# A change to a kernel

A Trainium2 kernel in raw Bass. Each change is traced through the code before it is run; then its result is given, and at the end why.

## The inputs

The reference program's inputs, by name, type and shape:

~~~text
L0_attn_x: float32 [1, 4096, 256]
L0_attn_rms_w: float32 [256]
L0_attn_W_in: float32 [256, 1024]
L0_attn_conv_w: float32 [512, 1, 4]
L0_attn_conv_b: float32 [512]
L0_attn_W_x: float32 [512, 544]
L0_attn_W_dt: float32 [512, 512]
L0_attn_A_log: float32 [512, 16]
L0_attn_W_out: float32 [512, 256]
L0_ffn_w1: float32 [8, 256, 704]
L0_ffn_w3: float32 [8, 256, 704]
L0_ffn_w2: float32 [8, 704, 256]
~~~

## The kernel

This version passes the check below. Parts that the changes do not touch are left out, as marked.

~~~python
import concourse.bass as bass
from concourse import mybir
from contextlib import ExitStack
f32 = mybir.dt.float32
bf16 = mybir.dt.bfloat16
ALU = mybir.AluOpType
ACT = mybir.ActivationFunctionType
def mamba_moe_layer(nc, x, rms_w, W_in, conv_w, conv_b, W_x, W_dt, A_log, W_out, w1, w3, w2, out):
    T, D = x.shape[1], x.shape[2]
    DI, N = A_log.shape
    TAPS = conv_w.shape[2]
    E, _, FF = w1.shape
    P = 128
    TC = T // E
    NT = TC // P
    KD = D // P
    ND = DI // P
    HALO = TAPS - 1
    NG = 2
    GPD = N // NG
    Q = ND * GPD
    NS = Q * NG
    RING = 4
    HC = 4
    LAG = 3
    AHEAD = 3
    SG = 4
    SQ = SG // NG
    DVE_BU = tuple(q for q in range(Q) if q % GPD in (0, 2, 4, 6, 7))
    POOL_BU = tuple(q for q in range(Q) if q not in DVE_BU)
    FT = FF // P
    FR = FF - FT * P
    W = 2 * N
    assert FR * 2 == P and Q % RING == 0 and Q % HC == 0 and TC == 512 and GPD * NG == N and N % SG == 0
    EPS = 1e-5
    ctx = ExitStack()
    with ctx:
        def sb(name, shape, dt=f32):
            return ctx.enter_context(nc.sbuf_tensor(name, shape, dt))
        def pb(name):
            return ctx.enter_context(nc.psum_tensor(name, [P, TC], f32))
        def sem(name):
            return ctx.enter_context(nc.semaphore(name))
# ... lines 44 to 53 left out
        xin = sb("xin", [P, NT, D])
        xT = sb("xT", [P, KD, TC])
        xpre = sb("xpre", [P, ND, HALO + TC])
        hb = sb("hb", [P, FT + 1, TC])
        x1 = sb("x1", [P, NT, D])
        xn2 = xin
        bc_s = hb[0:W, FT, :]
        w_a = sb("w_a", [P, KD * 2 * DI])
        wbc = sb("wbc", [P, ND, W])
        wout = sb("wout", [P, ND, D])
        cdiag = sb("cdiag", [P, ND, TAPS - 1, P])
        w13 = sb("w13", [P, KD, 2, FT * P])
        w13t = sb("w13t", [P, KD, P])
        w2s = sb("w2s", [P, FT + 1, D])
        ident = sb("ident", [P, P])
        a_neg = sb("a_neg", [P, ND, N])
        cw = sb("cw", [P, ND, TAPS])
        cb = sb("cb", [P, ND])
        rw = sb("rw", [P, KD])
        state = sb("state", [P, Q, NG])
        bn = sb("bn", [P, NT, 6])
# ... lines 75 to 81 left out
        taken = sb("taken", [1, 1])
        win = w_a[:, :].rearrange("p (k n) -> p k n", k=KD)
        wc = w_a[:, :].rearrange("p (k n) -> p k n", k=ND)
        win_kept = nc.dram_tensor("win_kept", [P, KD * 2 * DI], f32, kind="Internal")
        wc_kept = nc.dram_tensor("wc_kept", [P, ND * DI], f32, kind="Internal")
        bc_kept = nc.dram_tensor("bc_kept", [W, TC], f32, kind="Internal")
        wx_ld = hb[:, :, :].rearrange("p a b -> p (a b)")[:, 0:ND * (DI + W)].rearrange("p (k n) -> p k n", k=ND)
        wxT = ring[:, :, :, :].rearrange("p r g t -> p (r g) t")[:, 0:ND, :]
        wdt_ld = ring[:, :, :, :].rearrange("p r g t -> p (r g) t")[:, ND:2 * ND, :]
        ubank = pb("ubank")
        ybank = pb("ybank")
        ebank = [pb("ebank0"), pb("ebank1")]
        gbank = [pb(f"gbank{b}") for b in range(4)]
        NB = len(gbank)
        PLAN = [
            (0, "front", "XT", 0, 1.2), (2, "front", "IN", 0, 3.1), (2, "front", "IN", 1, 3.3), (3, "front", "IN", 2, 4.1),
            (3, "front", "IN", 3, 4.3), (4, "back", "YT", 3, 6.4), (5, "front", "CV", 0, 7.2), (6, "front", "CV", 1, 8.2),
            (7, "back", "M", 0, 8.4), (8, "back", "M", 1, 9.3), (9, "front", "CV", 2, 10.2), (10, "front", "CV", 3, 11.2),
            (12, "front", "RES", 0, 14.0), (12, "scan", "YT", 0, 15.3), (13, "front", "RES", 1, 14.1), (13, "front", "RES", 2, 15.0),
            (14, "front", "RES", 3, 15.2), (14, "back", "OXT", 0, 15.4), (15, "front", "BC", 0, 17.2), (16, "back", "GATE", 0, 17.3),
            (16, "back", "GATE", 1, 17.4), (17, "back", "GATE", 2, 18.2), (17, "back", "GATE", 3, 18.4), (18, "back", "GATE", 4, 19.2),
            (18, "back", "TAIL", 0, 23.4), (19, "back", "UP", 0, 21.3), (20, "scan", "YT", 1, 21.4), (20, "back", "UP", 1, 22.2),
            (21, "back", "UP", 2, 22.4), (21, "back", "UP", 3, 23.2), (22, "back", "UP", 4, 23.3), (22, "front", "DT", 0, 24.3),
            (23, "front", "DT", 1, 26.2), (24, "front", "DT", 2, 28.2), (25, "back", "DOWN", 0, 28.4), (27, "back", "DOWN", 1, 30.2),
            (28, "scan", "YT", 2, 30.3), (29, "front", "DT", 3, 32.3)]
        BANKS = {"XT": KD, "OXT": KD}
        USES = [(name, k * BANKS.get(name, 1) + j) for _, _, name, k, _ in PLAN for j in range(BANKS.get(name, 1))]
        PART = {(name, k): part for _, part, name, k, _ in PLAN}
        BANK, USED, out_at = {}, [[] for _ in range(NB)], [0.0] * NB
        for at, _, name, k, until in PLAN:
            for j in range(BANKS.get(name, 1)):
                b = min(range(NB), key=lambda b: out_at[b])
                use = (name, k * BANKS.get(name, 1) + j)
                BANK[use], out_at[b] = b, until
                USED[b].append(use)
        full = [sem(f"full{b}") for b in range(NB)]
        free = [sem(f"free{b}") for b in range(NB)]
        def known(i):
            return isinstance(i, int)
        def has_front(i):
            return not known(i) or i < E - 1
        def has_scan(i):
            return not known(i) or 0 <= i < E
        def has_back(i):
            return not known(i) or i >= 1
        def has_next(i):
            return not known(i) or i < E - 2
        def there(use, i):
            name, k = use
            part = PART[name, k // BANKS.get(name, 1)]
            return {"scan": has_scan, "back": has_back, "front": has_front}[part](i)
        def uses_of(b, i, before=None):
            uses = USED[b] if before is None else USED[b][:before]
            return sum(there(use, i) for use in uses)
        lacking = [2 * len(USED[b]) - uses_of(b, -1) - uses_of(b, 0) for b in range(NB)]
        def nth(i, name, k):
            b = BANK[name, k]
            p = USED[b].index((name, k))
            if known(i):
                return b, lacking[b] + sum(uses_of(b, j) for j in range(-1, i)) + uses_of(b, i, p) + 1
            return b, (i + 1) * len(USED[b]) + p + 1
        def wait_full(e, i, name, k):
            b, n = nth(i, name, k)
            e.wait_ge(full[b], n)
            return gbank[b]
        def wait_read(e, i, name, k):
            b, n = nth(i, name, k)
            e.wait_ge(free[b], n)
        def wait_read_before(e, i, name, k, to):
            if BANK[name, k] != BANK[to]:
                wait_read(e, i, name, k)
        def wait_free(e, i, name, k):
            b, n = nth(i, name, k)
            e.wait_ge(free[b], n - 1)
            return gbank[b]
        def wait_dt(e, c, d):
            wait_read(e, c - 1, "DT", d)
        def filled(ins, name, k):
            ins.then_inc(full[BANK[name, k]], 1)
        def read_out(ins, name, k):
            ins.then_inc(free[BANK[name, k]], 1)
        events = []
        class Event:
            def __init__(self, name, number):
                self.sem, self.number = sem("s_" + name), number
                events.append(self)
            def wait(self, e, c, j=None):
                n = (c + 1) * self.number + (self.number if j is None else j)
                if not known(n) or n > self.number:
                    e.wait_ge(self.sem, n)
            def by(self, ins):
                ins.then_inc(self.sem, 1)
# ... lines 174 to 187 left out
        sr_ok = Event("sr_ok", 1)
        bud_ok = Event("bud_ok", len(DVE_BU))
        bup_ok = Event("bup_ok", len(POOL_BU))
        e_ok = Event("e_ok", NS)
        h_ok = Event("h_ok", NS)
# ... lines 193 to 196 left out
        x1a_ok = Event("x1a_ok", NT)
# ... lines 198 to 200 left out
        xn2_ok = Event("xn2_ok", NT)
        silu_ok = Event("silu_ok", 3)
        def before(tiles, q):
            return sum(t < q for t in tiles)
        def wait_bu(e, c, q):
            if q in POOL_BU:
                bup_ok.wait(e, c, before(POOL_BU, q) + 1)
            else:
                bud_ok.wait(e, c, before(DVE_BU, q) + 1)
        def wait_all_bu(e, c, q):
            bup_ok.wait(e, c, before(POOL_BU, q))
            bud_ok.wait(e, c, before(DVE_BU, q))
        def tile_before(c, q, by):
            return (c, q - by) if q >= by else (c - 1, q - by + Q)
# ... lines 215 to 220 left out
        s_tc = sem("s_tc")
        POOL_CONSTS, DVE_CONSTS = 12, KD + ND * (TAPS - 1)
        spare = (ubank, ybank, *ebank)
        block = ctx.enter_context(nc.Block())
        def rows(t, c):
            return t[0, bass.ds(c * TC, TC), :].rearrange("(b p) d -> p b d", p=P)
        def run(e, table, group=None, first=None, always=False):
            def iteration(i):
                on = {"next": (has_next(i), i + 2), "handed": (not known(i) or i < E, i + 1), "front": (has_front(i), i + 1),
                      "set-up": (known(i) and i == -1, 0), "scan": (has_scan(i), i), "back": (has_back(i), i - 1), "any": (has_front(i) or has_back(i), i + 1)}
                if first and known(i) and i == 0:
                    first(i)
                for q in range(Q):
                    if group and (always or has_scan(i)):
                        group(i, q)
                    for at, part, job in table:
                        if at == q and on[part][0]:
                            job(on[part][1], i)
            for _, part, job in table:
                if part == "next":
                    job(0, -2)
            iteration(-1)
            iteration(0)
            with e.Fori(1, E - 2) as i:
                iteration(i)
            for i in range(E - 2, E + 1):
                iteration(i)
        @block.sync
        def _(e):
            for ev in events:
                e.sem_inc(ev.sem, ev.number)
            for b in range(NB):
                e.sem_inc(full[b], lacking[b])
                e.sem_inc(free[b], lacking[b])
            def load_x(c):
                e.dma_start(xin[:, :, :], rows(x, c)).then_inc(x_in.sem, 16)
            def load_x1(c):
                e.dma_start(x1[:, :, :], rows(x, c)).then_inc(x1_in.sem, 16)
            def load_w13(c):
                for j, w in enumerate((w1, w3)):
                    src = w[bass.ds(c, 1), :, :].rearrange("a (k p) f -> p (a k) f", p=P)
                    e.dma_start(w13[:, :, j, :], src[:, :, 0:FT * P]).then_inc(w13_in.sem, 16)
                    e.dma_start(w13t[:, :, j * FR:(j + 1) * FR], src[:, :, FT * P:FF]).then_inc(w13_in.sem, 16)
            def load_w2(c):
                e.dma_start(w2s[:, 0:FT, :], w2[bass.ds(c, 1), 0:FT * P, :].rearrange("a (k p) d -> p (a k) d", p=P)).then_inc(w2_in.sem, 16)
                e.dma_start(w2s[P - FR:P, FT:FT + 1, :], w2[bass.ds(c, 1), FT * P:FF, :].rearrange("a p d -> p a d")).then_inc(w2_in.sem, 16)
# ... lines 267 to 278 left out
            def load_b(c, g):
                wait_all_bu(e, c - 1, Q - GPD + SQ * (g + 1))
                bc_out.wait(e, c)
                e.dma_start(b_all[:, SG * g:SG * (g + 1), :], bc_kept[SG * g:SG * (g + 1), :].unsqueeze(0).broadcast_to([P, SG, TC])
                            ).then_inc(b_in[g].sem, 16)
            def load_c(c, g):
                ch_ok.wait(e, c - 1, Q - GPD + SQ * (g + 1))
                e.dma_start(c_all[:, SG * g:SG * (g + 1), :], bc_kept[N + SG * g:N + SG * (g + 1), :].unsqueeze(0).broadcast_to([P, SG, TC])
                            ).then_inc(c_in[g].sem, 16)
            def iteration(i):
                if has_scan(i):
                    load_c(i, N // SG - 1)
                if has_front(i):
                    if known(i) and i == -1:
                        wc_in.wait(e, 0)
                        e.dma_start(wc_kept[:, :], w_a[:, :]).then_inc(s_wk, 16)
                        e.wait_ge(s_wk, 32)
                    else:
                        wait_full(e, i, "RES", ND - 1)
                        e.dma_start(w_a[:, :], wc_kept[:, :]).then_inc(wc_in.sem, 16)
                if has_next(i):
                    wait_full(e, i, "XT", KD - 1)
                    if has_back(i):
                        wait_full(e, i, "OXT", KD - 1)
                    load_x(i + 2)
                if has_front(i):
                    wait_read(e, i, "BC", 0)
                    for g in range(N // SG):
                        b_in[g].wait(e, i)
                        c_in[g].wait(e, i)
                    e.dma_start(bc_kept[:, :], bc_s).then_inc(bc_out.sem, 16)
                if has_back(i) and (not known(i) or i < E):
                    wait_full(e, i, "UP", FT - 1)
                    load_w13(i)
                if has_front(i):
                    load_b(i + 1, 0)
                    load_c(i + 1, 0)
                    load_b(i + 1, 1)
                if has_back(i) and (not known(i) or i < E):
                    wait_full(e, i, "DOWN", NT // 2 - 1)
                    load_w2(i)
                if has_next(i):
                    wait_full(e, i, "DT", ND - 1)
                    e.dma_start(w_a[:, :], win_kept[:, :]).then_inc(win_in.sem, 16)
                if has_front(i):
                    load_b(i + 1, 2)
                    load_c(i + 1, 1)
                if has_back(i):
                    wait_read(e, i, "DOWN", NT // 2 - 1)
                    e.dma_start(rows(out, i - 1), x1[:, :, :]).then_inc(stored.sem, 16)
                if has_front(i):
                    load_b(i + 1, 3)
                    load_c(i + 1, 2)
                if has_back(i):
                    stored.wait(e, i - 1)
                    if not known(i) or i < E:
                        load_x1(i)
            e.wait_ge(s_c, KD)
            e.dma_start(win_kept[:, :], w_a[:, :]).then_inc(s_wk, 16)
            for i in range(-1, E + 1):
                iteration(i)
        @block.gpsimd
        def _(e):
            made = [0]
            def step(ins):
                made[0] += 1
                ins.then_inc(s_id, 1)
                e.wait_ge(s_id, made[0])
# ... lines 347 to 358 left out
            def hand_on(c, i):
                if not known(c) or c < E:
                    scales.wait(e, c)
                x1a_ok.wait(e, c - 2)
                kept_ok.by(e.tensor_tensor(kept[:, 1, :, :], kept[:, 0, :, :], zeros, ALU.add))
                kept_ok.wait(e, c, 1)
                if not known(c) or c < E:
                    kept_ok.by(e.tensor_tensor(kept[:, 0, :, :], st[:, 6:8, :], zeros, ALU.add))
            def front(c, i):
                m, v = mv[:, :, 0], mv[:, :, 1]
                stats.wait(e, c)
# ... lines 370 to 378 left out
                scales.by(e.tensor_scalar(st[:, 7, :], st[:, 3, :], 1.0, 1.0, ALU.mult, ALU.add))
            def u_of(d):
                def job(c, i):
                    wait_dt(e, c, d)
                    xs_ok.wait(e, c)
                    ub_ok.wait(e, c - 1, d + 1)
                    u_ok.by(e.tensor_tensor(u[:, d, :], dt_[:, d, :], xs[:, d, :], ALU.mult))
                return job
            def bu(c, q):
                d, n = q // GPD, q % GPD * NG
                u_ok.wait(e, c, d + 1)
                if d == 0:
                    b_in[n // SG].wait(e, c)
                cb, qb = tile_before(c, q, RING)
                ch_ok.wait(e, cb, qb + 1)
                st_ok.wait(e, cb, qb // 2 + 1)
                bup_ok.by(e.tensor_tensor(ring[:, q % RING, :, :], b_all[:, n:n + NG, :],
                                          u[:, d, :].unsqueeze(1).broadcast_to([P, NG, TC]), ALU.mult))
            def group(c, q):
                n = q % GPD * NG
                h_ok.wait(e, c, NG * (q + 1))
                if q < GPD:
                    c_in[n // SG].wait(e, c)
                y_ok.wait(e, c, q + 1 - HC)
                ch_ok.by(e.tensor_tensor(hc[:, q % HC, :, :], ring[:, q % RING, :, :], c_all[:, n:n + NG, :], ALU.mult))
                r = q + AHEAD
                if r < Q and r in POOL_BU:
                    bu(c, r)
                elif r >= Q and r - Q in POOL_BU and has_scan(c + 1):
                    bu(c + 1, r - Q)
            def first(c):
                for q in range(AHEAD):
                    if q in POOL_BU:
                        bu(c, q)
            def back(c, i):
                stats2.wait(e, c)
                xn2_ok.wait(e, c - 1)
                scales2.by(e.tensor_tensor(st2[:, 2, :], mv2[:, :, 0], minus, ALU.mult))
                scales2.by(e.tensor_scalar(st2[:, 0, :], mv2[:, :, 1], 1.0, EPS, ALU.mult, ALU.add))
                scales2.wait(e, c, 2)
                scales2.by(e.tensor_tensor(st2[:, 1, :], st2[:, 0, :], mhalf[:, 0, :], ALU.pow))
                scales2.wait(e, c, 3)
                scales2.by(e.tensor_tensor(st2[:, 3, :], st2[:, 2, :], st2[:, 1, :], ALU.mult))
            table = [(0, "scan", u_of(ND - 1)), (9, "back", back), (21, "handed", hand_on), (22, "next", front),
                     (24, "front", u_of(0)), (26, "front", u_of(1)), (28, "front", u_of(2))]
            run(e, table, group, first=first)
        @block.vector
        def _(e):
            def scale_weights():
                e.wait_ge(s_ld[0], 64)
                win_in.wait(e, 0)
                for k in range(KD):
                    e.tensor_scalar(win[:, k, :], win[:, k, :], rw[:, k:k + 1], None, ALU.mult).then_inc(s_c, 1)
                for d in range(ND):
                    for k in range(TAPS - 1):
                        e.tensor_scalar(cdiag[:, d, k, :], ident[:, :], cw[:, d, k:k + 1], None, ALU.mult).then_inc(s_c, 1)
            def weights_x(c, i):
                e.wait_ge(s_ld[1], 16)
                e.tensor_copy(wbc[:, :, :], wx_ld[:, :, DI:DI + W]).then_inc(s_tc, 1)
                for j in range(ND):
                    e.wait_ge(s_tr, j + 1)
                    e.tensor_copy(wxT[:, j, :], spare[j][:, :]).then_inc(s_tc, 1)
                wait_full(e, i, "RES", ND - 1)
                e.wait_ge(s_wk, 16)
                for k in range(ND):
                    e.wait_ge(s_tr, ND + k + 1)
                    e.tensor_copy(wc[:, k, :], spare[k][:, :]).then_inc(wc_in.sem, 16 // ND)
            def take():
                e.tensor_copy(taken[:, :], ident[0:1, 0:1])
            def row_stats(c, src, tmp, dst, first, second):
                for b in range(NT):
                    last = e.bn_stats(tmp[:, b, :], src[:, b, :])
                first.by(last)
                first.wait(e, c)
                take()
                for b in range(NT):
                    last = e.bn_aggr(dst[:, b, :], tmp[:, b, :])
                second.by(last)
            def x_stats(c, i):
                x_in.wait(e, c)
                stats.wait(e, c - 1)
                scales.wait(e, c - 1)
                row_stats(c, xin, bn, mv, bn_ok, stats)
            def dt_of(d):
                def job(c, i):
                    soft.wait(e, c, 3 * (d + 1))
                    e_ok.wait(e, c - 1, GPD * NG * (d + 1))
                    u_ok.wait(e, c - 1, d + 1)
                    bank = wait_full(e, i, "DT", d)
                    read_out(e.scalar_tensor_tensor(dt_[:, d, :], bank[:, :], 0.0, xpre[:, d, HALO:HALO + TC], ALU.max, ALU.add), "DT", d)
                return job
            def convolved(d):
                def job(c, i):
                    u_ok.wait(e, c - 1, d + 1)
                    bank = wait_full(e, i, "CV", d)
                    read_out(e.scalar_tensor_tensor(xs[:, d, :], xpre[:, d, HALO:HALO + TC], cw[:, d, HALO:TAPS], bank[:, :], ALU.mult, ALU.add),
                             "CV", d)
                return job
            def bu(c, q):
                d, n = q // GPD, q % GPD * NG
                ub_ok.wait(e, c, d + 1)
                if d == 0:
                    b_in[n // SG].wait(e, c)
                cb, qb = tile_before(c, q, RING)
                ch_ok.wait(e, cb, qb + 1)
                st_ok.wait(e, cb, qb // 2 + 1)
                bud_ok.by(e.tensor_tensor(ring[:, q % RING, :, :], b_all[:, n:n + NG, :],
                                          ubank[:, :].unsqueeze(1).broadcast_to([P, NG, TC]), ALU.mult))
            def first(c):
                bu(c, 0)
            def group(c, q):
                wait_bu(e, c, q)
                st_ok.wait(e, c - 1, q // 2 + 1)
                for n in range(NG):
# ... lines 493 to 495 left out
                    h_ok.by(e.tensor_tensor_scan(row, ebank[j % 2][:, :], row, initial=state[:, q, n:n + 1],
                                                 op0=ALU.mult, op1=ALU.add))
                if q + 1 < Q and q + 1 in DVE_BU:
                    bu(c, q + 1)
                elif q + 1 == Q and has_scan(c + 1):
                    bu(c + 1, 0)
            def gated(d):
                def job(c, i):
                    bank = wait_full(e, i, "YT", d)
                    sr_ok.wait(e, c)
                    read_out(e.tensor_tensor(sres[:, d, :], bank[:, :], sres[:, d, :], ALU.mult), "YT", d)
                return job
            def add_rows(name, t, ready):
                def job(c, i):
                    bank = wait_full(e, i, name, t)
                    ready.wait(e, c)
                    two = x1[:, 2 * t:2 * t + 2, :]
                    read_out(e.tensor_tensor(two, two, bank[:, :].rearrange("p (b d) -> p b d", b=2), ALU.add), name, t)
                return job
            def x1_stats(c, i):
                for t in range(NT // 2):
                    wait_read(e, i, "M", t)
                stats2.wait(e, c - 1)
                scales2.wait(e, c - 1)
                row_stats(c, x1, bn2, mv2, bn2_ok, stats2)
            def hidden(f):
                def job(c, i):
                    silu_ok.wait(e, c, 2)
                    bank = wait_full(e, i, "UP", f)
                    read_out(e.tensor_tensor(hb[:, f, :], hb[:, f, :], bank[:, :], ALU.mult), "UP", f)
                return job
            def hidden_tail(c, i):
                silu_ok.wait(e, c, 3)
                bank = wait_full(e, i, "TAIL", 0)
                read_out(e.tensor_tensor(hb[FR:P, FT, :], hb[FR:P, FT, :], bank[FR:P, :], ALU.mult), "TAIL", 0)
            e.wait_ge(s_id, POOL_CONSTS)
            table = [(0, "set-up", lambda c, i: scale_weights()), (14, "set-up", weights_x),
                     (5, "back", gated(ND - 1)), (6, "front", convolved(0)), (7, "front", convolved(1)),
                     (7, "back", add_rows("M", 0, x1a_ok)), (8, "back", add_rows("M", 1, x1a_ok)), (8, "back", x1_stats),
                     (9, "front", convolved(2)), (10, "front", convolved(3)),
                     (14, "scan", gated(0)), (20, "next", x_stats), (20, "scan", gated(1)), (20, "back", hidden(0)),
                     (21, "back", hidden(1)), (21, "back", hidden(2)), (22, "back", hidden(3)), (22, "back", hidden(4)),
                     (22, "back", hidden_tail), (24, "front", dt_of(0)), (25, "front", dt_of(1)), (27, "front", dt_of(2)),
                     (27, "back", add_rows("DOWN", 0, xn2_ok)), (29, "back", add_rows("DOWN", 1, xn2_ok)), (29, "scan", gated(2)),
                     (31, "front", dt_of(ND - 1))]
            run(e, table, group, first=first)
        @block.scalar
        def _(e):
            LOG_EXP = "natural_log_exp_and_others"
            e.preload_act_table_set(LOG_EXP)
            e.wait_ge(s_ld[0], 64)
            e.activation(a_neg[:, :, :], a_neg[:, :, :], ACT.Exp).then_inc(s_ca, 1)
            e.wait_ge(s_ca, 1)
            e.activation(a_neg[:, :, :], a_neg[:, :, :], ACT.Copy, scale=-1.0).then_inc(s_ca, 1)
            e.wait_ge(s_ca, 2)
            e.wait_ge(s_id, POOL_CONSTS)
            def group(c, q):
                d = q // GPD
                wait_dt(e, c, d)
                for n in range(NG):
# ... lines 556 to 558 left out
                    e_ok.by(e.activation(ebank[j % 2][:, :], dt_[:, d, :], ACT.Exp, scale=a_neg[:, d, k:k + 1]))
                if q % 2 == 0 and (q > 0 or not known(c) or c > 0):
                    cs, qs = tile_before(c, q, 2)
                    h_ok.wait(e, cs, NG * (qs + 2))
                    st_ok.by(e.activation(state[:, qs:qs + 2, :], ring[:, qs % RING:qs % RING + 2, :, TC - 1], ACT.Copy))
                if q + 1 < Q and (q + 1) % GPD == 0:
                    u_bank(c, d + 1)
                elif q + 1 == Q and has_scan(c + 1):
                    u_bank(c + 1, 0)
            def u_bank(c, d):
                u_ok.wait(e, c, d + 1)
                bud_ok.wait(e, c, before(DVE_BU, d * GPD))
                ub_ok.by(e.activation(ubank[:, :], u[:, d, :], ACT.Copy))
            def first(c):
                u_bank(c, 0)
            def move(name, k, i, dst, bias=None):
                bank = wait_full(e, i, name, k)
                if bias is None:
                    ins = e.activation(dst, bank[:, :], ACT.Copy)
                else:
                    ins = e.activation(dst, bank[:, :], ACT.Identity, bias=bias)
                read_out(ins, name, k)
            def normal(c, i):
                scales.wait(e, c)
                for b in range(NT):
                    xn_ok.by(e.activation(xin[:, b, :], xin[:, b, :], ACT.Identity,
                                          bias=st[:, 5, b:b + 1], scale=st[:, 2, b:b + 1]))
            def turned(name):
                def job(c, i):
                    for k in range(KD):
                        move(name, k, i, xT[:, k, :])
                return job
            def before_conv(*ds):
                def job(c, i):
                    for d in ds:
                        if not known(c) or c > 0:
                            wait_dt(e, c - 1, d)
                        move("IN", d, i, xpre[:, d, HALO:HALO + TC])
                return job
            def res(*ds):
                def job(c, i):
                    sr_ok.wait(e, c - 1)
                    for d in ds:
                        move("RES", d, i, sres_n[:, d, :])
                return job
            def silus(c, i):
                if not (has_front(i) or has_scan(i)):
                    return
                if has_front(i):
                    wait_read(e, i, "CV", ND - 1)
                    halo_ok.by(e.activation(xpre[:, :, 0:HALO], xpre[:, :, TC:TC + HALO], ACT.Copy))
                e.preload_act_table(ACT.Silu)
# ... lines 611 to 614 left out
                if has_scan(i):
                    wait_read(e, i - 1, "RES", ND - 1)
                    if has_back(i):
                        wait_full(e, i, "M", NT // 2 - 1)
                    sr_ok.by(e.activation(sres[:, :, :], sres_n[:, :, :], ACT.Silu))
                e.preload_act_table_set(LOG_EXP)
            def bc_read(c, i):
                bc_out.wait(e, c - 1)
                bank = wait_full(e, i, "BC", 0)
                read_out(e.activation(bc_s, bank[0:W, :], ACT.Copy), "BC", 0)
            def y_read(d):
                def job(c, i):
                    y_ok.wait(e, c, GPD * (d + 1))
                    if d > 0:
                        wait_full(e, c, "YT", d - 1)
                    elif has_back(c):
                        wait_full(e, c, "YT", ND - 1)
                    yv_ok.by(e.activation(yt[:, :], ybank[:, :], ACT.Copy))
                return job
            def softplus(d):
                def job(c, i):
                    raw, part = wait_full(e, i, "DT", d), xpre[:, d, HALO:HALO + TC]
                    soft.by(e.activation(part, raw[:, :], ACT.Abs))
                    soft.wait(e, c, 3 * d + 1)
                    soft.by(e.activation(part, part, ACT.Exp, scale=-1.0))
                    soft.wait(e, c, 3 * d + 2)
                    soft.by(e.activation(part, part, ACT.Ln, bias=1.0))
                return job
            def residual(c, i):
                x1_in.wait(e, c)
                kept_ok.wait(e, c + 1, 1)
                for b in range(NT):
                    x1a_ok.by(e.activation(x1[:, b, :], x1[:, b, :], ACT.Identity,
                                           bias=kept[:, 1, 0, b:b + 1], scale=kept[:, 1, 1, b:b + 1]))
            def normal2(c, i):
                scales2.wait(e, c)
                for b in range(NT):
                    xn2_ok.by(e.activation(xn2[:, b, :], x1[:, b, :], ACT.Identity,
                                           bias=st2[:, 3, b:b + 1], scale=st2[:, 1, b:b + 1]))
            def gate(*fs):
                def job(c, i):
                    for f in fs:
                        move("GATE", f, i, hb[:, f, :])
                return job
            def tails(c, i):
                bank = wait_full(e, i, "TAIL", 0)
                silu_ok.by(e.activation(hb[FR:P, FT, :], bank[0:FR, :], ACT.Copy))
            def gate_silus(c, i):
                e.preload_act_table(ACT.Silu)
                wait_read(e, i, "GATE", FT - 1)
                silu_ok.by(e.activation(hb[:, 0:FT, :], hb[:, 0:FT, :], ACT.Silu))
                silu_ok.wait(e, c, 1)
                silu_ok.by(e.activation(hb[FR:P, FT, :], hb[FR:P, FT, :], ACT.Silu))
                e.preload_act_table_set(LOG_EXP)
            table = [(1, "front", turned("XT")), (3, "back", y_read(ND - 1)), (3, "front", before_conv(0, 1)),
                     (4, "front", before_conv(2, 3)), (6, "back", residual), (11, "scan", y_read(0)), (12, "back", normal2),
                     (13, "any", silus), (14, "front", res(0, 1)), (15, "front", res(2, 3)), (15, "back", turned("OXT")),
                     (17, "front", bc_read), (17, "back", gate(0, 1)), (18, "back", gate(2, 3)), (19, "scan", y_read(1)),
                     (19, "back", gate(4)), (19, "back", tails), (20, "back", gate_silus), (23, "front", softplus(0)),
                     (25, "front", softplus(1)), (27, "scan", y_read(2)), (27, "front", softplus(2)), (28, "next", normal),
                     (30, "front", softplus(ND - 1))]
            run(e, table, group, first=first)
        @block.tensor
        def _(e):
            def product(out_ap, terms):
                for n, (a, b) in enumerate(terms):
                    last = e.matmul(out_ap, a, b, start=(n == 0), stop=(n == len(terms) - 1))
                return last
            def cols(n):
                return slice(n * P, (n + 1) * P)
            e.wait_ge(s_id, POOL_CONSTS)
            e.wait_ge(s_c, DVE_CONSTS)
            def weights_x(c, i):
                e.wait_ge(s_ld[1], 16)
                for j in range(ND):
                    for k in range(ND):
                        last = e.transpose(spare[j][:, cols(k)], wx_ld[:, k, cols(j)], ident[:, :])
                    last.then_inc(s_tr, 1)
                e.wait_ge(s_ld[2], 16)
                e.wait_ge(s_tc, 1 + ND)
                for k in range(ND):
                    product(spare[k][:, :], [(wxT[:, j, cols(k)], wdt_ld[:, j, :]) for j in range(ND)]).then_inc(s_tr, 1)
                wc_in.wait(e, 0)
                e.wait_ge(s_ld[4], 16)
            def group(i, q):
                c, q = tile_before(i, q, LAG)
                if not has_scan(c):
                    return
                d, k = q // GPD, q % GPD
# ... lines 704 to 706 left out
                for n in range(NG):
                    for b in range(NT):
                        last = e.matmul(ybank[:, cols(b)], hc[:, q % HC, n, cols(b)], ident[:, :], is_transpose=True,
                                        start=(k == 0 and n == 0 and b == 0),
                                        stop=(k == GPD - 1 and n == NG - 1 and b == NT - 1), skip_group_check=True)
                y_ok.by(last)
            def y_turn(d):
                def job(c, i):
                    yv_ok.wait(e, c, d + 1)
                    bank = wait_free(e, i, "YT", d)
                    for b in range(NT):
                        last = e.transpose(bank[:, cols(b)], yt[:, cols(b)], ident[:, :])
                    filled(last, "YT", d)
                return job
            def turn(name, src, done):
                def job(c, i):
                    done.wait(e, c)
                    for k in range(KD):
                        bank = wait_free(e, i, name, k)
                        for b in range(NT):
                            last = e.transpose(bank[:, cols(b)], src[:, b, cols(k)], ident[:, :])
                        filled(last, name, k)
                return job
            def project_in(name, d):
                def job(c, i):
                    if (name, d) == ("IN", 0):
                        win_in.wait(e, c)
                        for k in range(KD):
                            wait_read_before(e, i, "XT", k, ("IN", 0))
                    m = d + (ND if name == "RES" else 0)
                    bank = wait_free(e, i, name, d)
                    filled(product(bank[:, :], [(win[:, k, cols(m)], xT[:, k, :]) for k in range(KD)]), name, d)
                return job
            def convolve(d):
                def job(c, i):
                    wait_read_before(e, i, "IN", d, ("CV", d))
                    bank = wait_free(e, i, "CV", d)
                    filled(product(bank[:, :], [(cdiag[:, d, k, :], xpre[:, d, k:k + TC]) for k in range(TAPS - 1)]), "CV", d)
                return job
            def bc(c, i):
                xs_ok.wait(e, c)
                bank = wait_free(e, i, "BC", 0)
                filled(product(bank[0:W, :], [(wbc[:, k, :], xs[:, k, :]) for k in range(ND)]), "BC", 0)
            def dt_in(d):
                def job(c, i):
                    wc_in.wait(e, c)
                    bank = wait_free(e, i, "DT", d)
                    filled(product(bank[:, :], [(wc[:, k, cols(d)], xs[:, k, :]) for k in range(ND)]), "DT", d)
                return job
            def project(t):
                def job(c, i):
                    wait_read(e, i, "YT", ND - 1)
                    bank = wait_free(e, i, "M", t)
                    for b in range(2):
                        last = product(bank[:, b * D:(b + 1) * D], [(sres[:, k, cols(2 * t + b)], wout[:, k, :]) for k in range(ND)])
                    filled(last, "M", t)
                return job
            def expand(name, f):
                def job(c, i):
                    if (name, f) == ("GATE", 0):
                        w13_in.wait(e, c)
                        for k in range(KD):
                            wait_read_before(e, i, "OXT", k, ("GATE", 0))
                    bank = wait_free(e, i, name, f)
                    filled(product(bank[:, :], [(w13[:, k, int(name == "UP"), cols(f)], xT[:, k, :]) for k in range(KD)]), name, f)
                return job
            def tail(c, i):
                bank = wait_free(e, i, "TAIL", 0)
                filled(product(bank[:, :], [(w13t[:, k, :], xT[:, k, :]) for k in range(KD)]), "TAIL", 0)
            def contract(t):
                def job(c, i):
                    w2_in.wait(e, c)
                    wait_read(e, i, "TAIL", 0)
                    if t == 0:
                        wait_read_before(e, i, "UP", FT - 1, ("DOWN", 0))
                    bank = wait_free(e, i, "DOWN", t)
                    half(bank, 2 * t)
                return job
            def half(bank, b):
                tok = cols(b)
                return product(bank[:, b % 2 * D:(b % 2 + 1) * D], [(hb[:, f, tok], w2s[:, f, :]) for f in range(FT)]
                               + [(hb[FR:P, FT, tok], w2s[FR:P, FT, :])])
            def contract_on(t):
                def job(c, i):
                    filled(half(gbank[nth(i, "DOWN", t)[0]], 2 * t + 1), "DOWN", t)
                return job
            jobs = {"XT": lambda k: turn("XT", xin, xn_ok), "OXT": lambda k: turn("OXT", xn2, xn2_ok), "YT": y_turn,
                    "IN": lambda d: project_in("IN", d), "RES": lambda d: project_in("RES", d), "M": project, "CV": convolve,
                    "GATE": lambda f: expand("GATE", f), "UP": lambda f: expand("UP", f), "TAIL": lambda k: tail,
                    "BC": lambda k: bc, "DT": dt_in, "DOWN": contract}
            table = [(at, part, jobs[name](k)) for at, part, name, k, _ in PLAN]
            table += [(14, "set-up", weights_x), (26, "back", contract_on(0)), (28, "back", contract_on(1))]
            run(e, table, group, always=True)
_INS = ["L0_attn_x", "L0_attn_rms_w", "L0_attn_W_in", "L0_attn_conv_w", "L0_attn_conv_b", "L0_attn_W_x", "L0_attn_W_dt",
        "L0_attn_A_log", "L0_attn_W_out", "L0_ffn_w1", "L0_ffn_w3", "L0_ffn_w2"]
def kernel(**inputs):
    import numpy as _np
    import concourse.bacc as _bacc
    from concourse import mybir as _mybir
    from concourse.bass_utils import run_bass_kernel_spmd as _run
    nc = _bacc.Bacc("TRN2", target_bir_lowering=False, num_devices=1)
    arrays, args = {}, []
    for name in _INS:
        a = _np.ascontiguousarray(inputs[name])
        arrays[f"in_{name}_dram"] = a
        args.append(nc.dram_tensor(f"in_{name}_dram", a.shape, _mybir.dt.from_np(a.dtype), kind="ExternalInput").ap())
    shape = inputs["L0_attn_x"].shape
    args.append(nc.dram_tensor("out_dram", shape, f32, kind="ExternalOutput").ap())
# ... lines 815 to 818 left out
~~~

## The check

Each version is built for the chip and then run in the instruction-level simulator with its race detector on. The run must end, and the outputs must be finite and agree with the reference within bounds. A version can fail by a data race, a semaphore race, a deadlock, NaN or inf, wrong values, a read of memory that it has not written, or a refusal by the build. The simulator fills memory that was never written with NaN and refuses most reads of bytes that still belong to an earlier tile.

## Change 1, to the kernel above

~~~diff
--- before.py
+++ after.py
@@ -94,16 +94,16 @@
         gbank = [pb(f"gbank{b}") for b in range(4)]
         NB = len(gbank)
         PLAN = [
-            (0, "front", "XT", 0, 1.2), (2, "front", "IN", 0, 3.1), (2, "front", "IN", 1, 3.3), (3, "front", "IN", 2, 4.1),
-            (3, "front", "IN", 3, 4.3), (4, "back", "YT", 3, 6.4), (5, "front", "CV", 0, 7.2), (6, "front", "CV", 1, 8.2),
-            (7, "back", "M", 0, 8.4), (8, "back", "M", 1, 9.3), (9, "front", "CV", 2, 10.2), (10, "front", "CV", 3, 11.2),
-            (12, "front", "RES", 0, 14.0), (12, "scan", "YT", 0, 15.3), (13, "front", "RES", 1, 14.1), (13, "front", "RES", 2, 15.0),
-            (14, "front", "RES", 3, 15.2), (14, "back", "OXT", 0, 15.4), (15, "front", "BC", 0, 17.2), (16, "back", "GATE", 0, 17.3),
+            (0, "front", "IN", 0, 1.2), (0, "front", "IN", 1, 1.4), (1, "front", "IN", 2, 2.2), (1, "front", "IN", 3, 2.4),
+            (2, "front", "CV", 0, 4.2), (3, "front", "CV", 1, 5.2), (4, "back", "YT", 3, 5.4), (4, "front", "CV", 2, 6.2),
+            (5, "front", "CV", 3, 7.2), (6, "back", "M", 0, 8.3), (7, "back", "M", 1, 9.3), (10, "front", "RES", 0, 11.2),
+            (10, "front", "RES", 1, 11.4), (11, "front", "RES", 2, 12.2), (11, "front", "RES", 3, 12.4), (12, "scan", "YT", 0, 14.4),
+            (12, "front", "BC", 0, 14.2), (13, "front", "DT", 0, 18.3), (14, "back", "OXT", 0, 15.4), (16, "back", "GATE", 0, 17.2),
             (16, "back", "GATE", 1, 17.4), (17, "back", "GATE", 2, 18.2), (17, "back", "GATE", 3, 18.4), (18, "back", "GATE", 4, 19.2),
-            (18, "back", "TAIL", 0, 23.4), (19, "back", "UP", 0, 21.3), (20, "scan", "YT", 1, 21.4), (20, "back", "UP", 1, 22.2),
-            (21, "back", "UP", 2, 22.4), (21, "back", "UP", 3, 23.2), (22, "back", "UP", 4, 23.3), (22, "front", "DT", 0, 24.3),
-            (23, "front", "DT", 1, 26.2), (24, "front", "DT", 2, 28.2), (25, "back", "DOWN", 0, 28.4), (27, "back", "DOWN", 1, 30.2),
-            (28, "scan", "YT", 2, 30.3), (29, "front", "DT", 3, 32.3)]
+            (18, "back", "TAIL", 0, 23.5), (19, "back", "UP", 0, 21.3), (20, "scan", "YT", 1, 21.5), (20, "back", "UP", 1, 22.2),
+            (21, "back", "UP", 2, 22.4), (21, "back", "UP", 3, 23.2), (22, "back", "UP", 4, 23.4), (23, "front", "DT", 1, 25.3),
+            (24, "front", "DT", 2, 28.2), (25, "back", "DOWN", 0, 28.4), (27, "front", "DT", 3, 32.4), (28, "back", "DOWN", 1, 31.3),
+            (29, "scan", "YT", 2, 31.4), (30, "next", "XT", 0, 31.6)]
         BANKS = {"XT": KD, "OXT": KD}
         USES = [(name, k * BANKS.get(name, 1) + j) for _, _, name, k, _ in PLAN for j in range(BANKS.get(name, 1))]
         PART = {(name, k): part for _, part, name, k, _ in PLAN}
@@ -119,7 +119,7 @@
         def known(i):
             return isinstance(i, int)
         def has_front(i):
-            return not known(i) or i < E - 1
+            return not known(i) or -1 <= i < E - 1
         def has_scan(i):
             return not known(i) or 0 <= i < E
         def has_back(i):
@@ -129,16 +129,16 @@
         def there(use, i):
             name, k = use
             part = PART[name, k // BANKS.get(name, 1)]
-            return {"scan": has_scan, "back": has_back, "front": has_front}[part](i)
+            return {"scan": has_scan, "back": has_back, "front": has_front, "next": has_next}[part](i)
         def uses_of(b, i, before=None):
             uses = USED[b] if before is None else USED[b][:before]
             return sum(there(use, i) for use in uses)
-        lacking = [2 * len(USED[b]) - uses_of(b, -1) - uses_of(b, 0) for b in range(NB)]
+        lacking = [2 * len(USED[b]) - sum(uses_of(b, i) for i in (-2, -1, 0)) for b in range(NB)]
         def nth(i, name, k):
             b = BANK[name, k]
             p = USED[b].index((name, k))
             if known(i):
-                return b, lacking[b] + sum(uses_of(b, j) for j in range(-1, i)) + uses_of(b, i, p) + 1
+                return b, lacking[b] + sum(uses_of(b, j) for j in range(-2, i)) + uses_of(b, i, p) + 1
             return b, (i + 1) * len(USED[b]) + p + 1
         def wait_full(e, i, name, k):
             b, n = nth(i, name, k)
@@ -297,7 +297,7 @@
                         wait_full(e, i, "RES", ND - 1)
                         e.dma_start(w_a[:, :], wc_kept[:, :]).then_inc(wc_in.sem, 16)
                 if has_next(i):
-                    wait_full(e, i, "XT", KD - 1)
+                    wait_full(e, i - 1, "XT", KD - 1)
                     if has_back(i):
                         wait_full(e, i, "OXT", KD - 1)
                     load_x(i + 2)
@@ -420,7 +420,7 @@
                 scales2.wait(e, c, 3)
                 scales2.by(e.tensor_tensor(st2[:, 3, :], st2[:, 2, :], st2[:, 1, :], ALU.mult))
             table = [(0, "scan", u_of(ND - 1)), (9, "back", back), (21, "handed", hand_on), (22, "next", front),
-                     (24, "front", u_of(0)), (26, "front", u_of(1)), (28, "front", u_of(2))]
+                     (18, "front", u_of(0)), (25, "front", u_of(1)), (28, "front", u_of(2))]
             run(e, table, group, first=first)
         @block.vector
         def _(e):
@@ -529,15 +529,14 @@
                 bank = wait_full(e, i, "TAIL", 0)
                 read_out(e.tensor_tensor(hb[FR:P, FT, :], hb[FR:P, FT, :], bank[FR:P, :], ALU.mult), "TAIL", 0)
             e.wait_ge(s_id, POOL_CONSTS)
-            table = [(0, "set-up", lambda c, i: scale_weights()), (14, "set-up", weights_x),
-                     (5, "back", gated(ND - 1)), (6, "front", convolved(0)), (7, "front", convolved(1)),
-                     (7, "back", add_rows("M", 0, x1a_ok)), (8, "back", add_rows("M", 1, x1a_ok)), (8, "back", x1_stats),
-                     (9, "front", convolved(2)), (10, "front", convolved(3)),
-                     (14, "scan", gated(0)), (20, "next", x_stats), (20, "scan", gated(1)), (20, "back", hidden(0)),
-                     (21, "back", hidden(1)), (21, "back", hidden(2)), (22, "back", hidden(3)), (22, "back", hidden(4)),
-                     (22, "back", hidden_tail), (24, "front", dt_of(0)), (25, "front", dt_of(1)), (27, "front", dt_of(2)),
-                     (27, "back", add_rows("DOWN", 0, xn2_ok)), (29, "back", add_rows("DOWN", 1, xn2_ok)), (29, "scan", gated(2)),
-                     (31, "front", dt_of(ND - 1))]
+            table = [(0, "set-up", lambda c, i: scale_weights()), (12, "set-up", weights_x),
+                     (3, "front", convolved(0)), (4, "back", gated(ND - 1)), (4, "front", convolved(1)), (5, "front", convolved(2)),
+                     (6, "front", convolved(3)), (7, "back", add_rows("M", 0, x1a_ok)), (8, "back", add_rows("M", 1, x1a_ok)),
+                     (8, "back", x1_stats), (13, "scan", gated(0)), (17, "front", dt_of(0)), (20, "next", x_stats),
+                     (20, "scan", gated(1)), (20, "back", hidden(0)), (21, "back", hidden(1)), (21, "back", hidden(2)),
+                     (22, "back", hidden(3)), (22, "back", hidden(4)), (22, "back", hidden_tail), (24, "front", dt_of(1)),
+                     (27, "front", dt_of(2)), (27, "back", add_rows("DOWN", 0, xn2_ok)), (30, "back", add_rows("DOWN", 1, xn2_ok)),
+                     (30, "scan", gated(2)), (31, "front", dt_of(ND - 1))]
             run(e, table, group, first=first)
         @block.scalar
         def _(e):
@@ -666,13 +665,13 @@
                 silu_ok.wait(e, c, 1)
                 silu_ok.by(e.activation(hb[FR:P, FT, :], hb[FR:P, FT, :], ACT.Silu))
                 e.preload_act_table_set(LOG_EXP)
-            table = [(1, "front", turned("XT")), (3, "back", y_read(ND - 1)), (3, "front", before_conv(0, 1)),
-                     (4, "front", before_conv(2, 3)), (6, "back", residual), (11, "scan", y_read(0)), (12, "back", normal2),
-                     (13, "any", silus), (14, "front", res(0, 1)), (15, "front", res(2, 3)), (15, "back", turned("OXT")),
-                     (17, "front", bc_read), (17, "back", gate(0, 1)), (18, "back", gate(2, 3)), (19, "scan", y_read(1)),
-                     (19, "back", gate(4)), (19, "back", tails), (20, "back", gate_silus), (23, "front", softplus(0)),
-                     (25, "front", softplus(1)), (27, "scan", y_read(2)), (27, "front", softplus(2)), (28, "next", normal),
-                     (30, "front", softplus(ND - 1))]
+            table = [(1, "front", before_conv(0, 1)), (2, "front", before_conv(2, 3)), (3, "back", y_read(ND - 1)),
+                     (5, "back", residual), (8, "any", silus), (11, "scan", y_read(0)), (11, "front", res(0, 1)),
+                     (12, "front", res(2, 3)), (12, "back", normal2), (14, "front", bc_read), (15, "back", turned("OXT")),
+                     (16, "front", softplus(0)), (17, "back", gate(0, 1)), (18, "back", gate(2, 3)), (19, "scan", y_read(1)),
+                     (19, "back", gate(4)), (19, "back", tails), (20, "back", gate_silus), (23, "front", softplus(1)),
+                     (26, "front", softplus(2)), (27, "scan", y_read(2)), (28, "next", normal), (30, "front", softplus(ND - 1)),
+                     (31, "next", turned("XT"))]
             run(e, table, group, first=first)
         @block.tensor
         def _(e):
@@ -732,7 +731,7 @@
                     if (name, d) == ("IN", 0):
                         win_in.wait(e, c)
                         for k in range(KD):
-                            wait_read_before(e, i, "XT", k, ("IN", 0))
+                            wait_read(e, i - 1, "XT", k)
                     m = d + (ND if name == "RES" else 0)
                     bank = wait_free(e, i, name, d)
                     filled(product(bank[:, :], [(win[:, k, cols(m)], xT[:, k, :]) for k in range(KD)]), name, d)
@@ -744,6 +743,8 @@
                     filled(product(bank[:, :], [(cdiag[:, d, k, :], xpre[:, d, k:k + TC]) for k in range(TAPS - 1)]), "CV", d)
                 return job
             def bc(c, i):
+                if known(i) and i == -1:
+                    e.wait_ge(s_tc, 1)
                 xs_ok.wait(e, c)
                 bank = wait_free(e, i, "BC", 0)
                 filled(product(bank[0:W, :], [(wbc[:, k, :], xs[:, k, :]) for k in range(ND)]), "BC", 0)
@@ -795,7 +796,7 @@
                     "GATE": lambda f: expand("GATE", f), "UP": lambda f: expand("UP", f), "TAIL": lambda k: tail,
                     "BC": lambda k: bc, "DT": dt_in, "DOWN": contract}
             table = [(at, part, jobs[name](k)) for at, part, name, k, _ in PLAN]
-            table += [(14, "set-up", weights_x), (26, "back", contract_on(0)), (28, "back", contract_on(1))]
+            table += [(12, "set-up", weights_x), (26, "back", contract_on(0)), (29, "back", contract_on(1))]
             run(e, table, group, always=True)
 _INS = ["L0_attn_x", "L0_attn_rms_w", "L0_attn_W_in", "L0_attn_conv_w", "L0_attn_conv_b", "L0_attn_W_x", "L0_attn_W_dt",
         "L0_attn_A_log", "L0_attn_W_out", "L0_ffn_w1", "L0_ffn_w3", "L0_ffn_w2"]
~~~

### Trace

**Step 1: the diff in order.**
- PLAN: new order and times, so a new map of uses onto gbank0..3. XT becomes a "next" part at q=30. DT0 moves to 13, BC to 12, CV to 2..5, RES to 10..11.
- has_front gains a lower bound of -1. `there` learns "next". `lacking` and `nth` count from -2.
- Sync: load_x waits XT of i-1.
- Pool: u_of(0) at 18, u_of(1) at 25.
- Vector and scalar tables are reordered. turned("XT") is now "next" at 31, silus at 8, softplus(0) at 16.
- Tensor: IN0 waits for reads of XT(i-1), bc waits s_tc>=1 at i=-1, weights_x moves to 12, contract_on(1) to 29.

**Step 2: shapes.** `bank[:, b*D:(b+1)*D]` with two halves of 512 columns gives D=256, KD=2. w_a holds both KD·2·DI and ND·DI, so ND=4. Q=32 gives N=16, W=32. FT=5, FR=64. No buffer grows.

**Step 3: bank map, by running the min rule.**
- b0: IN0 CV0 CV3 RES1 BC OXT1 GATE1 GATE4 UP1 UP4 DOWN0 XT0 (12)
- b1: IN1 CV1 M0 RES2 DT0 UP0 UP2 DT1 DOWN1 XT1 (10)
- b2: IN2 YT3 M1 RES3 OXT0 GATE2 TAIL DT3 (8)
- b3: IN3 CV2 RES0 YT0 GATE0 GATE3 YT1 UP3 DT2 YT2 (10)

The total is 40, and the tensor engine fills them in PLAN order.

**Step 4: do the counts agree between known and looped i?** For b0, uses at -2 are XT0 only (1). At -1 they are IN0 CV0 CV3 RES1 BC XT0 (6), and at 0 also 6. lacking = 24-13 = 11. At i=-2 XT0 fills as n=12, needing free>=11, which sync's sem_inc supplies. At i=-1 IN0 has n = 11+1+0+1 = 13, so it waits free>=12. At i=1 IN0 has n=25 by the loop form `(i+1)*len+p+1` = 2·12+0+1. These agree.
The new wait names XT of i-1. In the loop at i=1 it asks 1·12+11+1 = 24. The real count of XT0 at i=0 is 11+1+6+5+1 = 24. For b1: lacking = 20-(1+5+5) = 9 (IN1 CV1 RES2 DT0 DT1... with XT1 makes 6, not 5).
Correction: b1 at -1 has IN1 CV1 RES2 DT0 DT1 XT1 = 6, so lacking = 20-13 = 7. XT1 at i=0 is 7+1+6+5+1 = 20, and the loop form gives 10+9+1 = 20. XT is last in both lists, so no missing later use upsets it.

**Step 5: prologue.** `if part == "next": job(0, -2)` runs x_stats on vector, front on pool, normal then turned on scalar, XT on tensor. Could scalar's wait on XT full close a cycle? Tensor first waits `s_c, DVE_CONSTS`, which scale_weights signals at vector q=0 of iteration -1. Vector reaches it after x_stats, which needs x_in only. Scalar is not involved, so no cycle forms.

**Step 6: set-up at i=-1.** At q=12 tensor runs BC, then weights_x, which is appended last. BC reads wbc, written by vector's `tensor_copy(wbc...).then_inc(s_tc, 1)`. The added `e.wait_ge(s_tc, 1)` closes that. Vector reaches that copy after convolved(3) at 6, which does not need BC. Does bc_read's write to `hb[0:W, FT, :]` hit wx_ld while it is being transposed? wx_ld ends at column 4·(512+32)=2176, while bc_s begins at 5·512=2560. Disjoint.
weights_x on vector overwrites w_a after RES3 full (tensor 11, before 12) and s_wk>=16. DT0 at 13 waits wc_in. Ring bytes under wxT and wdt_ld are first rewritten by bu(0,·), which needs u_ok, hence DT0 read, hence the completed PE products. The same chain protects the spare banks.

**Step 7: xT and xin lifetimes.** xT for c=i+2 is written at scalar 31 after XT full. Its previous readers UP and TAIL precede XT on PE, where matmuls complete in order as the Trainium skill's TensorE page says. IN0 waits both XT reads. RES at 10..11 still reads it, and turned("OXT") at 15 waits OXT full, behind RES. xin (also xn2) is rewritten by normal2 at scalar 12, after scalar's own wait for XT full in i-1. load_x(i+2) waits XT(i-1) and OXT(i). The last XT is at i=E-3, feeding IN at E-2, the last front.

**Step 8: a deadlock through bank reuse?** Fills against their previous reader, not all of them listed:
- CV3 needs CV0 read (vector 3); M0 needs CV1 (vector 4); M1 needs YT3 (vector 4).
- RES0..3 need CV2, CV3, M0, M1 (vector 5..8).
- YT0, BC, DT0, OXT0 need RES reads (scalar 11, 12). OXT1 needs BC, which scalar reads at 14 before OXT at 15.
- GATE0 needs YT0 (vector 13). UP0 needs DT0 (vector 17, after softplus(0) at scalar 16).
- YT1 needs GATE3 (scalar 18). UP2, UP3 need vector 20; UP4 needs vector 21.
- DT1 needs UP2 (21), DT2 needs UP3 (22), DOWN0 needs UP4, DT3 needs TAIL (22), DOWN1 needs DT1 (24), YT2 needs DT2 (27).
- XT0 needs DOWN0 (27). XT1 needs DOWN1, read at vector 30.

The last is tight: tensor at q=30 waits for vector at q=30. Vector there needs contract_on(1) at tensor 29. Its group(30) then makes bu(c,31), which needs ch_ok of tile 27. Pool group 27 waits y_ok 24, signalled at tensor q=26. Nothing needs tensor 31. Scalar 31 waits XT full only after its group and u_bank, so vector's e_ok is supplied.

**Step 9: earlier silus.** At scalar 8 it waits CV3 read (vector 6) and M1 full (tensor 7); M1 needs nothing of scalar 8. sres is overwritten after M has read it. res at 11 waits sr_ok(c-1), given at 8. softplus(0) at 16 uses xpre after CV reads and the halo copy. The hidden lines of silus are not used here.

**Step 10: earlier dt and u.** dt_of(0) at 17 overwrites dt_[:,0] after `e_ok.wait(c-1, 16)` and u_ok; scan q<8 is past. u_of(0) at 18 overwrites u[:,0] after `ub_ok.wait(c-1, 1)`; pool's own bu for q<8 are earlier. u_ok order stays 0,1,2,3. convolved(0) at 3 overwrites xs; DT3's read is behind vector's dt_of(3), and pool's read is behind u_ok.

**Step 11: before_conv and sync.** before_conv at 1 and 2 waits DT reads of i-1, finished at vector 31. Sync asks DOWN1 full (29) before DT3 full (27), and neither needs the win load that follows. residual at 5 waits x1_in and kept_ok from iteration i-1; load_x1 follows the DOWN1 read at 30. No cycle. The sync BC read wait comes after OXT full and neither needs it.

**Step 12: weighing.** No fault was found. The riskiest new access is XT carried across iterations, closed by `wait_read(e, i - 1, "XT", k)` with equal counts in known and looped form. Next is the wbc read, closed by the s_tc wait. The forecast is that the version passes, with some doubt left by the unprinted lines.

Verdict before the run: it passes the check (chance of passing: 87 in 100).

### Result

The version passed the check. It also gave the right result on a Trainium2 chip.

## Why change 1 passed

A near version failed with a data race:

~~~text
RaceCondition: Single-core race (core 0)
READ(wbc) without proper synchronization with prior op WRITE(wbc) which is DVE instruction #28, but this READ is only synchronized with DVE instructions through #27.
Prior Instruction I-1585 : DVE TensorCopy wait:S[s_ld1]>=16 out=[dt.float32@wbc_set:[[128, 128], [1, 128]]] in=[dt.float32@hb_set+512:[[3072, 128], [544, 4], [1, 32]]]  update:S[s_tc]++1
Current Instruction I-5082 :  PE Matmult wait:S[free0]>=16 out=[dt.float32@gbank0_set:[[512, 32], [1, 512]]] in=[dt.float32@xs_set:[[2048, 128], [1, 512]], dt.float32@wbc_set:[[128, 128], [1, 32]]] start_tensor_calc=True stop_tensor_calc=False tile_size=(128, 32) tile_position=(0, 0) 
~~~

From that version to this one:

~~~diff
--- before.py
+++ after.py
@@ -744,4 +744,6 @@
                 return job
             def bc(c, i):
+                if known(i) and i == -1:
+                    e.wait_ge(s_tc, 1)
                 xs_ok.wait(e, c)
                 bank = wait_free(e, i, "BC", 0)
~~~

The easiest break is the set-up trip, i=-1. Before the change, tensor ran `weights_x` at 14, with `e.wait_ge(s_tc, 1 + ND)`, and BC at 15, so the wbc copy was ordered by the way. Now BC is a PLAN entry at 12, and `(12, "set-up", weights_x)` is appended after it, so BC reads wbc first.

`xs_ok.wait(e, c)` covers only vector work up to the convolutions. On vector the wbc copy follows `convolved(3)`. The near version's message says this: the PE read was synchronized through DVE #27, while the wbc TensorCopy is #28, and #27 is likely the last convolution. The read carried only `free0>=16`, the BC bank wait: 11+1+4+1 = 17, less 1.

The differing line, `e.wait_ge(s_tc, 1)`, waits for exactly that copy, because it is the first increment of s_tc. No cycle forms: the copy needs s_ld[1] and vector's earlier jobs, none of which needs BC. Later trips only reread wbc. DT0 at 13 still stands behind `weights_x`.

The deciding rule comes from the message and agrees with the Trainium skill's overview: engines order each other only through semaphores. The near version on a chip is not run.

The trace in hindsight. The forecast was right. Step 6 decided it: BC runs before `weights_x` on tensor, and the added s_tc wait closes the wbc read. Step 3's bank map and its total of 40 recount exactly. Step 4's first b1 sum (5 uses, lacking 9) was corrected there to 6 and 7.

False, step 8: "Nothing needs tensor 31". Pool's `y_ok.wait(e, c, q + 1 - HC)` at q=0 of the next trip asks for the 29th signal (32-3), which tensor's group at 31 gives. No cycle follows, because tensor 30 needs nothing from that Pool group.

Step 9 leaned on `silus`, partly left out. The pass settles the doubt about unprinted lines for the run made.

To carry over. To carry over: when a table reorder moves a consumer ahead of a set-up job on the same queue, list the waits that job performed and check that each buffer the consumer reads on the first trip is still covered by a wait ahead of the read, its own or an earlier one on that queue.
